# Attention stage: finer interleaving of scores, maxima and weights-times-V across the PE, ACT, DVE and Pool engines

A Trainium2 kernel in raw Bass, reviewed for correctness before it was run.

## The reference

~~~python
import numpy as np
import jax
import jax.numpy as jnp
def _softmax(x, axis=-1):
    return jax.nn.softmax(x, axis=axis)
def _gelu(x):
    return jax.nn.gelu(x, approximate=True)
def _silu(x):
    return jax.nn.silu(x)
def _sigmoid(x):
    return jax.nn.sigmoid(x)
def _layernorm(x, axis=-1, eps=1e-05):
    m = jnp.mean(x, axis=axis, keepdims=True)
    v = jnp.var(x, axis=axis, keepdims=True)
    return (x - m) / jnp.sqrt(v + eps)
def _scatter_add(tgt, idx, src, axis=0):
    return tgt.at[idx].add(src)
def _segment_sum(src, seg, n):
    return jax.ops.segment_sum(src, seg, n)
kernel_name = 'mk_early_fusion_embed_d1_tok_img768_r4_34a771'
def setup_inputs(seed: int=0):
    np.random.seed(seed)
    _w = jnp.asarray
    def _rec_inputs():
        import jax
        import jax.numpy as jnp
        _rk = jax.random.key(seed)
        x = -0.000222058 + 0.999998 * jax.random.normal(jax.random.fold_in(_rk, 1), (8, 3, 518, 518), jnp.float32)
        x_txt = jax.random.randint(jax.random.fold_in(_rk, 51), (8, 32), 0, 12564, jnp.int32)
        return (x, x_txt)
    x, x_txt = _rec_inputs()
    def _L0_tok_setup():
        import jax, jax.numpy as jnp
        import numpy as np
        from jax import lax
        HIDDEN = 192
        C_IN = 3
        PATCH = 16
        SIDE = 32
        NUM_PATCHES = SIDE * SIDE
        def _position_ids(nb_h, nb_w):
            boundaries = np.arange(1.0 / SIDE, 1.0, 1.0 / SIDE, dtype=np.float32)
            frac_h = np.arange(0.0, 1.0 - 1e-06, 1.0 / nb_h, dtype=np.float32)
            frac_w = np.arange(0.0, 1.0 - 1e-06, 1.0 / nb_w, dtype=np.float32)
            bh = np.searchsorted(boundaries, frac_h, side='right')
            bw = np.searchsorted(boundaries, frac_w, side='right')
            return jnp.asarray((bh[:, None] * SIDE + bw).reshape(-1), dtype=jnp.int32)
        key = jax.random.key(seed)
        k1, k2, k3 = jax.random.split(key, 3)
        pixel_values = jax.random.normal(k1, (32, C_IN, 128, 128), dtype=jnp.float32)
        conv_w = jax.random.normal(k2, (HIDDEN, C_IN, PATCH, PATCH), dtype=jnp.float32) * 0.02
        conv_b = jnp.zeros((HIDDEN,), dtype=jnp.float32)
        pos_table = jax.random.normal(k3, (NUM_PATCHES, HIDDEN), dtype=jnp.float32) * 0.02
        return {'pixel_values': pixel_values, 'conv_w': conv_w, 'conv_b': conv_b, 'pos_table': pos_table}
    _L0_tok_all = _L0_tok_setup()
    _L0_tok_in = {k: v for k, v in _L0_tok_all.items() if k in ('conv_w', 'conv_b', 'pos_table')}
    del _L0_tok_all
    def _L0_txt_setup():
        import jax, jax.numpy as jnp
        import numpy as np
        VOCAB = 50257
        EMBED_DIM = 192
        key = jax.random.key(seed)
        k1, k2 = jax.random.split(key)
        x = jax.random.randint(k1, (8, 512), 0, VOCAB, dtype=jnp.int64 if jax.config.jax_enable_x64 else jnp.int32)
        weight = jax.random.normal(k2, (EMBED_DIM, VOCAB), dtype=jnp.float32)
        return {'x': x, 'weight': weight}
    _L0_txt_all = _L0_txt_setup()
    _L0_txt_in = {k: v for k, v in _L0_txt_all.items() if k in ('weight',)}
    del _L0_txt_all
    def _L0_attn_setup():
        import jax, jax.numpy as jnp
        import numpy as np
        B, S, D, DC, H = (4, 512, 192, 96, 12)
        HD = DC // H
        key = jax.random.key(seed)
        ks = jax.random.split(key, 8)
        std = 0.02
        return {'hidden_states': jax.random.normal(ks[0], (B, S, D), dtype=jnp.float32), 'W_attn': jax.random.normal(ks[1], (D, 3 * D), dtype=jnp.float32) * std, 'b_attn': jnp.zeros((3 * D,), dtype=jnp.float32), 'P_q': jax.random.normal(ks[2], (D, DC), dtype=jnp.float32) * std, 'P_k': jax.random.normal(ks[3], (D, DC), dtype=jnp.float32) * std, 'P_v': jax.random.normal(ks[4], (D, DC), dtype=jnp.float32) * std, 'W_back': jax.random.normal(ks[5], (DC, D), dtype=jnp.float32) * std, 'W_proj': jax.random.normal(ks[6], (D, D), dtype=jnp.float32) * std, 'b_proj': jnp.zeros((D,), dtype=jnp.float32)}
    _L0_attn_all = _L0_attn_setup()
    _L0_attn_in = {k: v for k, v in _L0_attn_all.items() if k in ('W_attn', 'b_attn', 'P_q', 'P_k', 'P_v', 'W_back', 'W_proj', 'b_proj')}
    del _L0_attn_all
    def _L0_ffn_setup():
        import jax, jax.numpy as jnp
        import numpy as np
        EMBED_DIM = 192
        FF_MULT = 4
        HIDDEN = EMBED_DIM * FF_MULT
        BATCH, SEQ = (32, 256)
        EPS = 1e-06
        def rmsnorm(x, g):
            return x * jax.lax.rsqrt(jnp.mean(x * x, axis=-1, keepdims=True) + EPS) * g
        def act_quant(x):
            scale = 127.0 / jnp.clip(jnp.max(jnp.abs(x), axis=-1, keepdims=True), 1e-05, None)
            return jnp.clip(jnp.round(x * scale), -128.0, 127.0) / scale
        def weight_quant(w):
            scale = 1.0 / jnp.clip(jnp.mean(jnp.abs(w)), 1e-05, None)
            return jnp.clip(jnp.round(w * scale), -1.0, 1.0) / scale
        def bitlinear(x, w, g):
            xn = rmsnorm(x, g)
            xq = xn + jax.lax.stop_gradient(act_quant(xn) - xn)
            wq = w + jax.lax.stop_gradient(weight_quant(w) - w)
            return jnp.einsum('bsd,fd->bsf', xq, wq)
        key = jax.random.key(seed)
        k1, k2, k3 = jax.random.split(key, 3)
        x = jax.random.normal(k1, (BATCH, SEQ, EMBED_DIM), dtype=jnp.float32)
        w1 = jax.random.normal(k2, (HIDDEN, EMBED_DIM), dtype=jnp.float32) * 0.02
        w2 = jax.random.normal(k3, (EMBED_DIM, HIDDEN), dtype=jnp.float32) * 0.02
        g1 = jnp.ones((EMBED_DIM,), dtype=jnp.float32)
        g2 = jnp.ones((HIDDEN,), dtype=jnp.float32)
        return {'x': x, 'w1': w1, 'g1': g1, 'w2': w2, 'g2': g2}
    _L0_ffn_all = _L0_ffn_setup()
    _L0_ffn_in = {k: v for k, v in _L0_ffn_all.items() if k in ('w1', 'g1', 'w2', 'g2')}
    del _L0_ffn_all
    return {'x': x, 'x_txt': x_txt, 'L0_tok_conv_w': _L0_tok_in['conv_w'], 'L0_tok_conv_b': _L0_tok_in['conv_b'], 'L0_tok_pos_table': _L0_tok_in['pos_table'], 'L0_txt_weight': _L0_txt_in['weight'], 'L0_attn_W_attn': _L0_attn_in['W_attn'], 'L0_attn_b_attn': _L0_attn_in['b_attn'], 'L0_attn_P_q': _L0_attn_in['P_q'], 'L0_attn_P_k': _L0_attn_in['P_k'], 'L0_attn_P_v': _L0_attn_in['P_v'], 'L0_attn_W_back': _L0_attn_in['W_back'], 'L0_attn_W_proj': _L0_attn_in['W_proj'], 'L0_attn_b_proj': _L0_attn_in['b_proj'], 'L0_ffn_w1': _L0_ffn_in['w1'], 'L0_ffn_g1': _L0_ffn_in['g1'], 'L0_ffn_w2': _L0_ffn_in['w2'], 'L0_ffn_g2': _L0_ffn_in['g2']}
def reference(x, x_txt, L0_tok_conv_w, L0_tok_conv_b, L0_tok_pos_table, L0_txt_weight, L0_attn_W_attn, L0_attn_b_attn, L0_attn_P_q, L0_attn_P_k, L0_attn_P_v, L0_attn_W_back, L0_attn_W_proj, L0_attn_b_proj, L0_ffn_w1, L0_ffn_g1, L0_ffn_w2, L0_ffn_g2):
    import jax
    import jax.numpy as jnp
    def _L0_tok_ref(pixel_values, conv_w, conv_b, pos_table):
        import jax, jax.numpy as jnp
        import numpy as np
        from jax import lax
        HIDDEN = 192
        C_IN = 3
        PATCH = 16
        SIDE = 32
        NUM_PATCHES = SIDE * SIDE
        def _position_ids(nb_h, nb_w):
            boundaries = np.arange(1.0 / SIDE, 1.0, 1.0 / SIDE, dtype=np.float32)
            frac_h = np.arange(0.0, 1.0 - 1e-06, 1.0 / nb_h, dtype=np.float32)
            frac_w = np.arange(0.0, 1.0 - 1e-06, 1.0 / nb_w, dtype=np.float32)
            bh = np.searchsorted(boundaries, frac_h, side='right')
            bw = np.searchsorted(boundaries, frac_w, side='right')
            return jnp.asarray((bh[:, None] * SIDE + bw).reshape(-1), dtype=jnp.int32)
        B, _, H, W = pixel_values.shape
        nb_h, nb_w = (H // PATCH, W // PATCH)
        patches = lax.conv_general_dilated(pixel_values, conv_w, window_strides=(PATCH, PATCH), padding='VALID', dimension_numbers=('NCHW', 'OIHW', 'NCHW'))
        patches = patches + conv_b[None, :, None, None]
        embeddings = patches.reshape(B, HIDDEN, nb_h * nb_w).transpose(0, 2, 1)
        pos_ids = _position_ids(nb_h, nb_w)
        pos_emb = pos_table[pos_ids]
        return embeddings + pos_emb[None, :, :]
    def _L0_txt_ref(x, weight):
        import jax, jax.numpy as jnp
        import numpy as np
        VOCAB = 50257
        EMBED_DIM = 192
        return jnp.take(weight.T, x, axis=0)
    def _L0_attn_ref(hidden_states, W_attn, b_attn, P_q, P_k, P_v, W_back, W_proj, b_proj):
        import jax, jax.numpy as jnp
        import numpy as np
        B, S, D, DC, H = (4, 512, 192, 96, 12)
        HD = DC // H
        b, s, _ = hidden_states.shape
        qkv = hidden_states @ W_attn + b_attn
        q, k, v = jnp.split(qkv, 3, axis=-1)
        q = q @ P_q
        k = k @ P_k
        v = v @ P_v
        split = lambda t: t.reshape(b, s, H, HD).transpose(0, 2, 1, 3)
        qh, kh, vh = (split(q), split(k), split(v))
        scores = jnp.einsum('bhqd,bhkd->bhqk', qh, kh) / jnp.sqrt(jnp.float32(HD))
        causal = jnp.tril(jnp.ones((s, s), dtype=scores.dtype))
        scores = scores * causal + -10000.0 * (1.0 - causal)
        weights = jax.nn.softmax(scores, axis=-1)
        ctx = jnp.einsum('bhqk,bhkd->bhqd', weights, vh)
        ctx = ctx.transpose(0, 2, 1, 3).reshape(b, s, DC)
        out = ctx @ W_back
        out = out @ W_proj + b_proj
        return out
    def _L0_ffn_ref(x, w1, g1, w2, g2):
        import jax, jax.numpy as jnp
        import numpy as np
        EMBED_DIM = 192
        FF_MULT = 4
        HIDDEN = EMBED_DIM * FF_MULT
        BATCH, SEQ = (32, 256)
        EPS = 1e-06
        def rmsnorm(x, g):
            return x * jax.lax.rsqrt(jnp.mean(x * x, axis=-1, keepdims=True) + EPS) * g
        def act_quant(x):
            scale = 127.0 / jnp.clip(jnp.max(jnp.abs(x), axis=-1, keepdims=True), 1e-05, None)
            return jnp.clip(jnp.round(x * scale), -128.0, 127.0) / scale
        def weight_quant(w):
            scale = 1.0 / jnp.clip(jnp.mean(jnp.abs(w)), 1e-05, None)
            return jnp.clip(jnp.round(w * scale), -1.0, 1.0) / scale
        def bitlinear(x, w, g):
            xn = rmsnorm(x, g)
            xq = xn + jax.lax.stop_gradient(act_quant(xn) - xn)
            wq = w + jax.lax.stop_gradient(weight_quant(w) - w)
            return jnp.einsum('bsd,fd->bsf', xq, wq)
        h = jax.nn.gelu(bitlinear(x, w1, g1), approximate=False)
        return bitlinear(h, w2, g2)
    h = _L0_tok_ref(x, L0_tok_conv_w, L0_tok_conv_b, L0_tok_pos_table)
    h = jnp.concatenate([h, _L0_txt_ref(x_txt, L0_txt_weight)], axis=1)
    h = h + _L0_attn_ref(_layernorm(h, axis=-1), L0_attn_W_attn, L0_attn_b_attn, L0_attn_P_q, L0_attn_P_k, L0_attn_P_v, L0_attn_W_back, L0_attn_W_proj, L0_attn_b_proj)
    h = h + _L0_ffn_ref(_layernorm(h, axis=-1), L0_ffn_w1, L0_ffn_g1, L0_ffn_w2, L0_ffn_g2)
    return h
_drawn_inputs = setup_inputs
def setup_inputs(seed=0):
    import zlib
    import numpy as np
    out = dict(_drawn_inputs(seed))
    spreads = {'L0_tok_conv_b': (0.0, 0.1),
     'L0_attn_b_attn': (0.0, 0.8),
     'L0_attn_b_proj': (0.0, 0.8),
     'L0_ffn_g1': (1.0, 0.6),
     'L0_ffn_g2': (1.0, 0.6)}
    factors = {'L0_attn_W_attn': 8.0,
     'L0_attn_P_q': 8.0,
     'L0_attn_P_k': 8.0,
     'L0_attn_P_v': 8.0,
     'L0_attn_W_back': 8.0,
     'L0_attn_W_proj': 8.0}
    for name, (base, spread) in spreads.items():
        noise = np.random.default_rng([zlib.crc32(name.encode()), seed]).standard_normal(out[name].shape)
        drawn = base * np.exp(spread * noise) if base else spread * noise
        out[name] = jnp.asarray(drawn.astype(out[name].dtype))
    for name, factor in factors.items():
        out[name] = (out[name] * factor).astype(out[name].dtype)
    return out
~~~

## The kernel before

This version passed the check below.

Parts that the change does not touch are left out, as marked.

~~~python
from contextlib import ExitStack
import concourse.bass as bass
import numpy as np
from concourse import mybir
F32 = mybir.dt.float32
BF16 = mybir.dt.bfloat16
F16 = mybir.dt.float16
I32 = mybir.dt.int32
ALU = mybir.AluOpType
ACT = mybir.ActivationFunctionType
AX_X = mybir.AxisListType.X
P = 128
B, C_IN, IMG, PATCH = 8, 3, 518, 16
SIDE = IMG // PATCH
NPATCH = SIDE * SIDE
NTXT = 32
S = NPATCH + NTXT
D, DC, H = 192, 96, 12
HD = DC // H
DH = D // 2
DFF = 768
KC = C_IN * PATCH * PATCH
KT = KC // P
NT = NPATCH // P
NTT = NT + 1
GRP = 4
W = GRP * P
HALVES = NT // GRP
NGRP = B * HALVES
TXT_TILES = B * NTXT // P
NPART = 6
KROWS = NPART * HD
MROW = 64
KALL = MROW + 4
EXP_SHIFT = 10.375
VW = HD + 1
VP = 3
TOK = B * S
CT = TOK // P
FT = DFF // P
UPW = DFF // 2
NEG = -1.0e30
MAGIC = 1.5 * 2.0 ** 23
LN_EPS, RMS_EPS, Q_EPS = 1e-5, 1e-6, 1e-5
PARTS_Q = (0, 1, 2, 0, 1, 0)
PARTS_K = (0, 0, 0, 1, 1, 2)
def s2_chunks(j):
    left = S - P * j
    n = -(-left // 512)
    w = -(-left // (n * 32)) * 32
    return [(c * w, min(w, left - c * w)) for c in range(n)]
ORDER = range(NT, -1, -1)
CHUNKS = [(j, a, w) for j in ORDER for a, w in s2_chunks(j)]
NS2 = len(CHUNKS)
DONE_AT = [max(n for n, c in enumerate(CHUNKS) if c[0] == j) + 1 for j in range(NTT)]
POFF = [sum(S - P * i for i in range(j)) for j in range(NTT)]
PCOLS = POFF[NT] + NTXT
S1_USES = [(i, 0, P * (i + 1)) for i in range(NT)] + [(NT, 0, NPATCH), (NT, NPATCH, NTXT)]
NS1 = len(S1_USES)
S1_AT = [2, 1, 1, 1, 1, 1, 1, 2]
RUNS = [(0, 512), (512, 512), (NPATCH, NTXT)]
POOL_CHUNKS = [n for n in range(NS2) if n % 3 == 2 and n < NS2 - 3]
DVE_CHUNKS = [n for n in range(NS2) if n not in POOL_CHUNKS]
BEHIND = 1
AV_OUT_AT = 2
AV_START = 3
def low_counts(n):
    back = 0 if n >= 0 else 1
    last = n + back * NS2
    return [sum(c <= last for c in chunks) - back * len(chunks) for chunks in (DVE_CHUNKS, POOL_CHUNKS)]
HEADS = B * H
CR = H * VW
RING2, RING3, RING5 = 2, 3, 5
CONSTANTS = 7
NSETUP = 16
SUM_STEPS = 11 + NT + 2
WEIGHT_STEPS = SUM_STEPS + 16
FIRST, SECOND = 11, 9
NORM = 6
def early_fusion_kernel(nc, xT, idx, conv_w, conv_b, pos, emb, w_attn, p_q, p_k, p_v, w_back, w_proj, b_proj,
                        sum_rows, row_of_ones, w1, g1, w2, g2, out):
    q_dram = nc.dram_tensor("q_stacked", (B * DC, NPART, S), BF16, kind="Internal").ap()
    k_dram = nc.dram_tensor("k_stacked", (B * DC, NPART, S), BF16, kind="Internal").ap()
    v_dram = nc.dram_tensor("v_tiles", (B, H, P, NTT, VW, VP), BF16, kind="Internal").ap()
    c_dram = nc.dram_tensor("context", (HEADS, VW * VP, S), F32, kind="Internal").ap()
    h_dram = nc.dram_tensor("embedded", (B, S, D), F32, kind="Internal").ap()
    h2_dram = nc.dram_tensor("attended", (TOK, D), F32, kind="Internal").ap()
    with ExitStack() as ctx:
        def sb(name, shape, dt=F32):
            return ctx.enter_context(nc.sbuf_tensor(name, shape, dt))
        def sem(name):
            return ctx.enter_context(nc.semaphore(name))
        psum = ctx.enter_context(nc.psum_tensor("psum", [P, 8, 512], F32))
        identf = sb("identf", [P, P])
        ident = sb("ident", [P, P], BF16)
        tri = sb("tri", [P, P], BF16)
        ones = sb("ones", [P, P])
        halfneg = sb("halfneg", [P, GRP])
        idx_sb = sb("idx_sb", [P, TXT_TILES], I32)
# ... lines 100 to 131 left out
        vrest = sb("vrest", [P, GRP, H, HD])
        qs = sb("qs", [P, RING3, S], BF16)
        ks = sb("ks", [P, RING3, S], BF16)
        vs = sb("vs", [P, RING3, NTT, VW * VP], BF16)
        w32 = sb("w32", [P, RING5, 512])
# ... lines 137 to 150 left out
        def region(*shape):
# ... lines 152 to 155 left out
            flat = shared[:, at:at + size]
            return flat.rearrange("p (r c) -> p r c", r=shape[0]) if len(shape) > 1 else flat
        hC = region(RING3, D)
        gl = region(RING3, DFF)
# ... lines 160 to 188 left out
        parts_step, parts_ready = sem("parts_step"), sem("parts_ready")
        s2_done, exp_done = sem("s2_done"), sem("exp_done")
        maxT_done, maxT_in = sem("maxT_done"), sem("maxT_in")
        av_read = sem("av_read")
        lo_by_dve, lo_by_pool, av_step = sem("lo_by_dve"), sem("lo_by_pool"), sem("av_step")
        av_stored = [sem(f"av_stored{i}") for i in range(RING3)]
        batch_loaded = [sem("batch_loaded0"), sem("batch_loaded1")]
# ... lines 196 to 208 left out
        block = ctx.enter_context(nc.Block())
        def own_wait(eng):
            eng.sem_inc(waits_met, 1)
        def stage_c(eng, first, second):
            first(0, 0, 0)
            with eng.Fori(0, CT // RING3 - 1) as i:
                for k in range(RING3):
                    first(i * RING3 + k + 1, (k + 1) % RING3, i + (k + 1) // RING3)
                    second(i * RING3 + k, k, i)
            for t in range(CT - RING3, CT):
                if t < CT - 1:
                    first(t + 1, (t + 1) % RING3, (t + 1) // RING3)
                second(t, t % RING3, t // RING3)
        def stage_b(head_step, eng):
            for k in range(RING3):
                head_step(k, k, 0, k == 0, False)
            with eng.Fori(1, HEADS // RING3 - 1) as i:
                for k in range(RING3):
# ... lines 227 to 231 left out
        def v_psum(tiles):
            return vP[:, 0:tiles, :].rearrange("p t (h c) -> p t h c", h=H)
        def low_part(eng, n, j, a, w):
            rows = P if j < NT else NTXT
            cols = slice(POFF[j] + a, POFF[j] + a + w)
# ... lines 237 to 254 left out
        def _(sp):
# ... lines 256 to 332 left out
            for k in range(RING3):
                load_head(k, k)
            def head_io(seq, k, lap, first, last):
                sp.wait_ge(av_read, seq + 2)
                for r, (q0, w) in enumerate(RUNS):
# ... lines 338 to 352 left out
            def store_batch(b, k, more):
                for t in range(NTT):
                    rows = P if t < NT else NTXT
                    sp.wait_ge(h2_ready, b * NTT + t + 1 + RING3)
                    sp.dma_start(h2_dram[bass.ds(b * S + t * P, rows), :],
# ... lines 358 to 362 left out
            with sp.Fori(0, B // RING2 - 1) as i:
                for k in range(RING2):
                    store_batch(i * RING2 + k, k, True)
            for k in range(RING2):
                store_batch(B - RING2 + k, k, False)
            for k in range(RING3):
                sp.wait_ge(h2_stored[k], 16 * (1 + B * NTT // RING3))
# ... lines 370 to 386 left out
        def _(pool):
            for s, n in ((h_ready, RING2), (h_stored[0], 16), (h_stored[1], 16), (zT_done, 1), (zT_copied, 2), (v_done, 1),
                         (rest_ready, 2), (v_copied, 1), (qk_stored, 16 * 2 * NPART), (v_stored, 16),
                         (s1_read, RING2), (maxT_in, 2), (exp_done, RING3), (av_read, 1), *((q, 48) for q in av_stored), (av_step, NTT),
                         (lo_by_dve, RING5), (lo_by_pool, RING5), (sums_done, 3), (rden_ready, 3), (cxn_ready, 3), (proj_done, NTT), (h2_ready, RING3), *((q, 16) for q in h2_stored),
                         *((q, 16) for q in out_stored), (x1T_done, 1), (x1T_copied, 1), (gelu_done, 1), (x2T_done, 1),
                         (x2T_copied, 1), (second_step, SECOND)):
                pool.sem_inc(s, n)
            nc.gpsimd.memset(ident[:], 0.0).then_inc(const_step, 1)
            nc.gpsimd.memset(identf[:], 0.0).then_inc(const_step, 1)
            nc.gpsimd.memset(tri[:], 0.0).then_inc(const_step, 1)
            nc.gpsimd.memset(halfneg[:], -0.5).then_inc(const_step, 1)
            pool.wait_ge(const_step, 4)
            nc.gpsimd.affine_select(out=ident[:], in_=ident[:], compare_op=ALU.not_equal, fill=1.0, base=0,
                                    pattern=[[-1, P]], channel_multiplier=1).then_inc(const_step, 1)
            nc.gpsimd.affine_select(out=identf[:], in_=identf[:], compare_op=ALU.not_equal, fill=1.0, base=0,
                                    pattern=[[-1, P]], channel_multiplier=1).then_inc(const_step, 1)
            nc.gpsimd.affine_select(out=tri[:], in_=tri[:], compare_op=ALU.is_ge, fill=NEG, base=0,
                                    pattern=[[1, P]], channel_multiplier=-1).then_inc(const_step, 1)
            pool.wait_ge(idx_loaded, 16)
# ... lines 407 to 410 left out
            def rstd_group(g, tiles):
                pool.wait_ge(aggr_done, g + 1)
                own_wait(pool)
                nc.gpsimd.tensor_scalar(veA[:, 0:tiles], mvA[:, 0:tiles, 1], LN_EPS, None, ALU.add
                                        ).then_inc(eps_added, 1)
# ... lines 416 to 420 left out
            rstd_group(NGRP, TXT_TILES)
            def low_parts(seq, k, lap, first, last):
                for m, n in enumerate(POOL_CHUNKS):
                    j, a, w = CHUNKS[n]
                    pool.wait_ge(exp_done, seq * NS2 + n + 1 + RING3)
                    low_part(nc.gpsimd, n, j, a, w).then_inc(lo_by_pool, 1)
            stage_b(low_parts, pool)
            def sum_parts(b, k, lap):
# ... lines 429 to 436 left out
            def norm_first(t, k, lap):
# ... lines 438 to 441 left out
                pool.wait_ge(first_step, t * FIRST + 2)
                own_wait(pool)
                link(1, nc.gpsimd.tensor_scalar(s[:, 0:1], mvC[:, 1:2], LN_EPS, None, ALU.add))
                link(2, nc.gpsimd.tensor_tensor(s[:, 1:2], s[:, 0:1], halfneg[:, 0:1], ALU.pow))
                link(3, nc.gpsimd.tensor_tensor(s[:, 2:3], mvC[:, 1:2], s[:, 1:2], ALU.mult))
                link(4, nc.gpsimd.tensor_tensor(s[:, 3:4], s[:, 2:3], s[:, 1:2], ALU.mult))
                own_wait(pool)
                link(5, nc.gpsimd.tensor_scalar(s[:, 4:5], s[:, 3:4], RMS_EPS, None, ALU.add))
                nc.gpsimd.tensor_tensor(s[:, 5:6], s[:, 4:5], halfneg[:, 0:1], ALU.pow).then_inc(norm_step, 1)
            def norm_second(t, k, lap):
# ... lines 452 to 455 left out
                pool.wait_ge(second_step, t * SECOND + SECOND + 1)
                own_wait(pool)
                nc.gpsimd.tensor_scalar(s[:, 11:12], s[:, 10:11], 1.0 / DFF, RMS_EPS, ALU.mult, ALU.add
                                        ).then_inc(rms2_step, 1)
# ... lines 460 to 463 left out
        def _(act):
# ... lines 465 to 471 left out
                for which in range(2):
                    act.wait_ge(qk_done, g * 2 + which + 1)
                    nc.scalar.copy(split[:, which, 0, 0:cols], qkP[which][:, 0:cols]).then_inc(hi_ready, 1)
                act.wait_ge(v_done, g + 2)
                act.wait_ge(v_stored, g * 16 + 16)
                nc.scalar.copy(v_part(0, tiles), v_psum(tiles)).then_inc(vhi_ready, 1)
            act.wait_ge(weights_step, WEIGHT_STEPS)
            with act.Fori(0, NGRP) as g:
                group_a(g, GRP)
            group_a(NGRP, TXT_TILES)
            def maxima_in(seq, k):
                act.wait_ge(maxT_done, seq * 2 + 1)
                nc.scalar.copy(qs[MROW:MROW + 3, k, 0:NPATCH], s1P[0][MROW:MROW + 3, :]).then_inc(maxT_in, 1)
                act.wait_ge(maxT_done, seq * 2 + 2)
                nc.scalar.copy(qs[MROW:MROW + 3, k, NPATCH:S], s1P[1][MROW:MROW + 3, 0:NTXT]).then_inc(maxT_in, 1)
            def av_out(seq, k, lap):
                act.wait_ge(av_step, seq * NTT + NTT + NTT)
                act.wait_ge(av_stored[k], lap * 48 + 48)
                nc.scalar.copy(av[:, k, :], avP).then_inc(av_read, 1)
            def exps(seq, k, lap, first, last):
                for n, (j, a, w) in enumerate(CHUNKS):
                    rows = P if j < NT else NTXT
                    cols = slice(POFF[j] + a, POFF[j] + a + w)
                    act.wait_ge(s2_done, seq * NS2 + n + 1)
                    d, p = low_counts(n - RING5)
                    act.wait_ge(lo_by_dve, seq * len(DVE_CHUNKS) + d + RING5)
                    act.wait_ge(lo_by_pool, seq * len(POOL_CHUNKS) + p + RING5)
                    nc.scalar.activation(w32[0:rows, n % RING5, 0:w], s2P[n % RING3][0:rows, 0:w], ACT.Exp)
                    if a == 0:
                        act.wait_ge(av_step, seq * NTT + NT - j + 1)
                    nc.scalar.activation(whi[0:rows, cols], s2P[n % RING3][0:rows, 0:w], ACT.Exp).then_inc(exp_done, 1)
                    if n == AV_OUT_AT and not first:
                        av_out(seq - 1, (k - 1) % RING3, lap if k else lap - 1)
                if not last:
                    maxima_in(seq + 1, (k + 1) % RING3)
                else:
                    av_out(seq, k, lap)
            act.wait_ge(weights_step, WEIGHT_STEPS)
            maxima_in(0, 0)
            stage_b(exps, act)
            def up_first(t, k, lap):
                act.wait_ge(x1T_done, t + 2)
                nc.scalar.copy(x1T[:], x1TP).then_inc(x1T_copied, 1)
                act.wait_ge(up_done, t + 1)
                act.wait_ge(first_step, t * FIRST + FIRST)
                nc.scalar.activation(gl[:, k, :].rearrange("p (a f) -> p a f", a=2), upP, ACT.Gelu,
                                     scale=stC[:, k, 13:14]).then_inc(gelu_done, 1)
            def down_second(t, k, lap):
                act.wait_ge(x2T_done, t + 2)
                nc.scalar.copy(x2T[:], x2TP).then_inc(x2T_copied, 1)
            stage_c(act, up_first, down_second)
        @block.vector
        def _(dve):
            count = [0]
            def link(ins):
                count[0] += 1
                ins.then_inc(weights_step, 1)
                dve.wait_ge(weights_step, count[0])
            for ap, value in ((ones[:], 1.0), (zT[DH:DH + 1, 1, :], 1.0), (vA[:, :, :, HD, 0], 1.0),
                              (vA[:, :, :, HD, 1], 0.0), (vA[:, :, :, HD, 2], 0.0), (psum[:, 7, :], 0.0),
                              (qs[32:MROW], 0.0), (qs[MROW:96], EXP_SHIFT), (ks[32:MROW], 0.0), (ks[MROW:96], 1.0),
                              (nmax[:], 0.0)):
                link(nc.vector.memset(ap, value))
            dve.wait_ge(setup_loaded, 16 * NSETUP)
            for t in range(NT):
                link(nc.vector.tensor_tensor(posb[:, t, :], posb[:, t, :], convb[:], ALU.add))
            link(nc.vector.tensor_reduce(wsum[0:DH, 0:1], w1f[:].rearrange("p a f -> p (a f)"), AX_X, ALU.add,
                                         apply_absolute_value=True))
            link(nc.vector.tensor_reduce(wsum[:, 1:2], w2f[:].rearrange("p a f -> p (a f)"), AX_X, ALU.add,
                                         apply_absolute_value=True))
            assert count[0] == SUM_STEPS
            dve.wait_ge(folded, 1)
            for m in range(3):
                factor = HD ** -0.5 if m == 0 else 1.0
                for a in range(2):
                    link(nc.vector.tensor_scalar(wqkv[0:DH + a, a, m, :], foldP[a][0:DH + a, m, :], factor, None, ALU.mult))
# ... lines 548 to 550 left out
            link(nc.vector.tensor_scalar(wdq[:], wscale[:], 1.0 / 127.0, None, ALU.mult))
            for n, (wf, wq, rows) in enumerate(((w1f, w1q, DH), (w2f, w2q, P))):
                link(nc.vector.tensor_scalar(wf[:], wf[:], winv[0:rows, n:n + 1], 1.0, ALU.mult, ALU.min))
                link(nc.vector.tensor_scalar(wf[:], wf[:], -1.0, MAGIC, ALU.max, ALU.add))
                link(nc.vector.tensor_scalar(wq[:], wf[:], MAGIC, None, ALU.subtract))
            assert count[0] == WEIGHT_STEPS
            def group_a(b, half, tiles, text):
                g = b * HALVES + half
                n0 = g * GRP
                for t in range(tiles):
                    if text:
# ... lines 562 to 564 left out
                        nc.vector.tensor_copy(hA[:, half, t, :], txt[:, t, :]).then_inc(h_ready, 1)
                    else:
                        if t == 0:
                            dve.wait_ge(h_stored[half], b * 16 + 16)
# ... lines 569 to 574 left out
                for t in range(tiles):
                    dve.wait_ge(stats_done, n0 + t + 1)
                    own_wait(dve)
                    last = nc.vector.bn_aggr(mvA[:, t, :], bnA[:, t, :])
                last.then_inc(aggr_done, 1)
# ... lines 580 to 596 left out
                nc.vector.tensor_tensor(vrest[:, 0:tiles], v_psum(tiles), v_part(0, tiles), ALU.subtract
                                        ).then_inc(vrest_ready, 1)
                dve.wait_ge(vrest_ready, g + 1)
                nc.vector.tensor_copy(v_part(1, tiles), vrest[:, 0:tiles]).then_inc(vmid_ready, 1)
                dve.wait_ge(vmid_ready, g + 1)
                nc.vector.tensor_tensor(v_part(2, tiles), vrest[:, 0:tiles], v_part(1, tiles), ALU.subtract
                                        ).then_inc(v_copied, 1)
            with dve.Fori(0, B) as b:
                for half in range(HALVES):
                    group_a(b, half, GRP, False)
            group_a(B, 0, TXT_TILES, True)
            def maxima(seq, uses):
                for u in uses:
                    i, k0, w = S1_USES[u]
                    rows = P if i < NT else NTXT
                    col = i + (k0 > 0)
                    dve.wait_ge(s1_done, seq * NS1 + u + 1)
                    nc.vector.tensor_reduce(nmax[0:rows, col:col + 1], s1P[u % RING2][0:rows, 0:w], AX_X, ALU.max,
                                            negate=True).then_inc(s1_read, 1)
            def split_maxima(seq):
                dve.wait_ge(s1_read, seq * NS1 + NS1 + RING2)
                nc.vector.tensor_tensor(nmax[0:NTXT, NT:NTT], nmax[0:NTXT, NT:NTT], nmax[0:NTXT, NTT:NTT + 1], ALU.min
                                        ).then_inc(parts_step, 1)
                dve.wait_ge(parts_step, seq * 4 + 1)
                nc.vector.tensor_copy(nmparts[:, :, 0], nmax[:, 0:NTT]).then_inc(parts_step, 1)
                dve.wait_ge(parts_step, seq * 4 + 2)
                nc.vector.tensor_tensor(nmrest[:], nmax[:, 0:NTT], nmparts[:, :, 0], ALU.subtract).then_inc(parts_step, 1)
                dve.wait_ge(parts_step, seq * 4 + 3)
                nc.vector.tensor_copy(nmparts[:, :, 1], nmrest[:]).then_inc(parts_step, 1)
                dve.wait_ge(parts_step, seq * 4 + 4)
                nc.vector.tensor_tensor(nmparts[:, :, 2], nmrest[:], nmparts[:, :, 1], ALU.subtract
                                        ).then_inc(parts_ready, 1)
            def weights_and_maxima(seq, k, lap, first, last):
                u, done = 0, 0
                for step_n, j in enumerate(ORDER):
                    if not last and step_n < len(S1_AT):
                        maxima(seq + 1, range(u, u + S1_AT[step_n]))
                        u += S1_AT[step_n]
                        if u == NS1:
                            split_maxima(seq + 1)
                    for n in DVE_CHUNKS:
                        jj, a, w = CHUNKS[n]
                        if jj == j:
                            dve.wait_ge(exp_done, seq * NS2 + n + 1 + RING3)
                            low_part(nc.vector, n, j, a, w).then_inc(lo_by_dve, 1)
            maxima(0, range(NS1))
            split_maxima(0)
            stage_b(weights_and_maxima, dve)
            def normalise(b, k, lap):
                for c in range(3):
                    n = b * 3 + c
                    cols = slice(c * (S // 3), (c + 1) * (S // 3))
                    dve.wait_ge(sums_done, n + 1 + 3)
                    nc.vector.reciprocal(rden[:, cols], sumsP[c]).then_inc(rden_ready, 1)
                    dve.wait_ge(rden_ready, n + 1 + 3)
                    if c == 0:
                        dve.wait_ge(proj_done, b * NTT + NTT)
                    nc.vector.tensor_tensor(cxn[0:CR, cols], cxs[:, cols], rden[:, cols], ALU.mult
                                            ).then_inc(cxn_ready, 1)
                for t in range(NTT):
                    n = b * NTT + t
                    rows = P if t < NT else NTXT
                    dve.wait_ge(proj_done, n + 1 + NTT)
                    dve.wait_ge(h2_stored[t % RING3], (b * (NTT // RING3) + t // RING3) * 16 + 16)
                    nc.vector.tensor_tensor(h2B[0:rows, t % RING3, :], projP[t % RING3][0:rows], hB[0:rows, k, t, :], ALU.add
                                            ).then_inc(h2_ready, 1)
            with dve.Fori(0, B // RING2) as i:
                for k in range(RING2):
                    dve.wait_ge(batch_loaded[k], i * 48 + 48)
                    normalise(i * RING2 + k, k, i)
            def quant_first(t, k, lap):
                s, h = stC[:, k, :], hC[:, k, :]
                base = t * FIRST
                def link(m, ins):
                    ins.then_inc(first_step, 1)
                    dve.wait_ge(first_step, base + m)
                dve.wait_ge(hC_loaded[k], lap * 16 + 16)
                link(1, nc.vector.bn_stats(bnC[:], h))
                own_wait(dve)
                nc.vector.bn_aggr(mvC[:], bnC[:]).then_inc(first_step, 1)
                dve.wait_ge(norm_step, t * NORM + 2)
                link(3, nc.vector.tensor_scalar(uC, h, mvC[:, 0:1], s[:, 1:2], ALU.subtract, ALU.mult))
                link(4, nc.vector.tensor_tensor(uC, uC, g1b[:], ALU.mult))
                link(5, nc.vector.tensor_reduce(s[:, 6:7], uC, AX_X, ALU.max, apply_absolute_value=True))
                dve.wait_ge(norm_step, t * NORM + NORM)
                link(6, nc.vector.tensor_scalar(s[:, 7:8], s[:, 6:7], s[:, 5:6], Q_EPS, ALU.mult, ALU.max))
# ... lines 683 to 689 left out
            def quant_second(t, k, lap):
# ... lines 691 to 698 left out
                dve.wait_ge(scaled, t + 1)
                link(2, nc.vector.tensor_reduce(s[:, 14:15], uF, AX_X, ALU.max, apply_absolute_value=True))
                dve.wait_ge(rms2_step, t * 2 + 2)
                link(3, nc.vector.tensor_scalar(s[:, 15:16], s[:, 14:15], s[:, 12:13], Q_EPS, ALU.mult, ALU.max))
# ... lines 703 to 715 left out
        def _(pe):
            mm = nc.tensor.matmul
            pe.wait_ge(setup_loaded, 16 * NSETUP)
            for a in range(2):
                for m in range(3):
                    for jj in range(2):
                        mm(foldP[a][0:DH + a, m, :], wat[:, 2 * m + jj, a * DH:a * DH + DH + a], pqkv[:, 2 * m + jj, :],
                           start=jj == 0, stop=jj == 1)
            for jj in range(2):
                mm(woutP, wbt[:, jj, :], wpj[:, jj, :], start=jj == 0, stop=jj == 1)
            pe.wait_ge(weights_step, SUM_STEPS)
            mm(wsumP[:, 0:1], ones[0:DH, :], wsum[0:DH, 0:1], start=True, stop=True)
            mm(wsumP[:, 1:2], ones[:], wsum[:, 1:2], start=True, stop=True).then_inc(folded, 1)
            pe.wait_ge(weights_step, WEIGHT_STEPS)
            pe.wait_ge(const_step, CONSTANTS)
            def group_a(g, half, lap, tiles):
                n0 = g * GRP
                if half is not None:
                    pe.wait_ge(x_loaded[half], lap * 16 + 16)
                    for t in range(tiles):
                        pe.wait_ge(h_ready, n0 + t + 1)
                        for k in range(KT):
                            last = mm(convP[t % RING2], xt[:, half, k, t * P:t * P + P], convw[:, k, :],
                                      start=k == 0, stop=k == KT - 1)
                        last.then_inc(conv_done, 1)
# ... lines 741 to 748 left out
                for which in range(2):
                    pe.wait_ge(rest_ready, g * 2 + which + 1)
                    for a in range(2):
                        last = mm(qkP[which][:, 0:cols], wqkv[0:DH + a, a, which, :], zT[0:DH + a, a, 0:cols],
                                  start=a == 0, stop=a == 1)
                    last.then_inc(qk_done, 1)
                pe.wait_ge(v_copied, g + 1)
                for t in range(tiles):
                    for a in range(2):
                        last = mm(vP[:, t, :], zT[0:DH + a, a, t * P:t * P + P], wqkv[0:DH + a, a, 2, :],
                                  start=a == 0, stop=a == 1)
                last.then_inc(v_done, 1)
# ... lines 761 to 764 left out
            def row_scores(seq, par, u):
                i, k0, w = S1_USES[u]
                rows = P if i < NT else NTXT
                place = s1P[u % RING2]
                pe.wait_ge(s1_read, seq * NS1 + u + 1)
                if u < RING2:
                    pe.wait_ge(maxT_in, seq * 2 + u + 1)
                if rows < P:
                    own_wait(pe)
                diag = P * i - k0 if i < NT or k0 else None
                for c in range(0, w, 512):
                    cw = min(512, w - c)
                    last = mm(place[0:rows, c:c + cw], qs[0:KROWS, par, P * i:P * i + rows],
                              ks[0:KROWS, par, k0 + c:k0 + c + cw], start=True, stop=True, skip_group_check=True)
                    if diag is not None and c <= diag < c + cw:
                        last = mm(place[0:rows, diag:diag + rows], tri[0:rows, 0:rows], ident[0:rows, 0:rows],
                                  start=False, stop=True, skip_group_check=True)
                last.then_inc(s1_done, 1)
            def maxima_as_rows(seq):
                pe.wait_ge(parts_ready, seq + 1)
                for t in range(NT):
                    last = mm(s1P[0][MROW:MROW + 3, P * t:P * t + P], nmparts[:, t, :], ident[:], start=True, stop=True)
                last.then_inc(maxT_done, 1)
                mm(s1P[1][MROW:MROW + 3, 0:NTXT], nmparts[0:NTXT, NT, :], ident[0:NTXT, 0:NTXT], start=True, stop=True
                   ).then_inc(maxT_done, 1)
            def times_v(seq, k, j):
                d, p = low_counts(DONE_AT[j] - 1)
                pe.wait_ge(lo_by_dve, seq * len(DVE_CHUNKS) + d + RING5)
                pe.wait_ge(lo_by_pool, seq * len(POOL_CHUNKS) + p + RING5)
                keys = P if j < NT else NTXT
                if j == NT:
                    pe.wait_ge(av_read, seq + 1)
                    own_wait(pe)
                for r, (q0, w) in enumerate(RUNS):
                    lo = max(P * j, q0)
                    if lo >= q0 + w:
                        continue
                    cols = slice(POFF[j] + lo - P * j, POFF[j] + q0 + w - P * j)
                    opening = j == (q0 + w - 1) // P
                    for part in (whi, wlo):
                        last = mm(avP[32 * r:32 * r + VW * VP, lo - q0:w], vs[0:keys, k, j, :], part[0:keys, cols],
                                  start=opening and part is whi, stop=True, skip_group_check=True)
                return last
            def scores_and_products(seq, k, lap, first, last):
                nxt = (k + 1) % RING3
                pe.wait_ge(maxT_in, seq * 2 + 2 + 2)
                if not last:
                    pe.wait_ge(qkv_loaded[nxt], (lap + (k + 1) // RING3) * 64 + 64)
                n, u = 0, 0
                for step_n, j in enumerate(ORDER):
                    keys = P if j < NT else NTXT
                    for a, w in s2_chunks(j):
                        place = s2P[n % RING3]
                        pe.wait_ge(exp_done, seq * NS2 + n + 1)
                        if keys < P:
                            own_wait(pe)
                        done = mm(place[0:keys, 0:w], ks[0:KALL, k, P * j:P * j + keys],
                                  qs[0:KALL, k, P * j + a:P * j + a + w], start=True, stop=True, skip_group_check=True)
                        if a == 0:
                            done = mm(place[0:keys, 0:keys], ident[0:keys, 0:keys], tri[0:keys, 0:keys],
                                      start=False, stop=True, skip_group_check=True)
                        done.then_inc(s2_done, 1)
                        n += 1
                    if not last and step_n < len(S1_AT):
                        for _ in range(S1_AT[step_n]):
                            row_scores(seq + 1, nxt, u)
                            u += 1
                    if step_n == BEHIND and not first:
                        times_v(seq - 1, (k - 1) % RING3, 0).then_inc(av_step, 1)
                    if step_n >= AV_START:
                        for jj in ORDER[0 if step_n == AV_START else step_n - 1:step_n]:
                            times_v(seq, k, jj).then_inc(av_step, 1)
                if not last:
                    maxima_as_rows(seq + 1)
                else:
                    times_v(seq, k, 0).then_inc(av_step, 1)
            pe.wait_ge(qkv_loaded[0], 64)
            for u in range(NS1):
                row_scores(0, 0, u)
            maxima_as_rows(0)
            stage_b(scores_and_products, pe)
            def project(b, k, lap):
                pe.wait_ge(cxs_step, b * 2 + 2)
                for c in range(3):
                    n = b * 3 + c
                    pe.wait_ge(rden_ready, n + 1)
                    mm(sumsP[c], sumrow[:], cxs[:, c * (S // 3):(c + 1) * (S // 3)], start=True, stop=True
                       ).then_inc(sums_done, 1)
                pe.wait_ge(cxn_ready, b * 3 + 3 + 3)
                for t in range(NTT):
                    n = b * NTT + t
                    rows = P if t < NT else NTXT
                    pe.wait_ge(h2_ready, n + 1)
                    mm(projP[t % RING3][0:rows], cxn[:, P * t:P * t + rows], wout[:], start=True, stop=True
                       ).then_inc(proj_done, 1)
            with pe.Fori(0, B // RING2) as i:
                for k in range(RING2):
                    project(i * RING2 + k, k, i)
            pe.wait_ge(h2_ready, B * NTT + RING3)
            def up_first(t, k, lap):
                pe.wait_ge(first_step, t * FIRST + FIRST - 1)
                pe.wait_ge(x1T_copied, t + 1)
                for a in range(2):
                    last = nc.tensor.transpose(x1TP[:, a, :], xqC[:, a * DH:a * DH + DH], ident[:])
                last.then_inc(x1T_done, 1)
                pe.wait_ge(gelu_done, t + 1)
                pe.wait_ge(x1T_copied, t + 2)
                for half in range(2):
                    for a in range(2):
                        last = mm(upP[:, half, :], x1T[:, a, :], w1q[:, a, half * UPW:half * UPW + UPW],
                                  start=a == 0, stop=a == 1)
                last.then_inc(up_done, 1)
            def down_second(t, k, lap):
                pe.wait_ge(second_step, t * SECOND + SECOND + 7)
                pe.wait_ge(x2T_copied, t + 1)
                for f in range(FT):
                    last = nc.tensor.transpose(x2TP[:, f, :], xqF[:, f * P:f * P + P], ident[:])
                last.then_inc(x2T_done, 1)
                pe.wait_ge(x2T_copied, t + 2)
                for f in range(FT):
                    last = mm(downP, x2T[:, f, :], w2q[:, f, :], start=f == 0, stop=f == FT - 1)
                last.then_inc(down_done, 1)
            stage_c(pe, up_first, down_second)
def kernel(**inputs):
# ... lines 889 to 923 left out
    }
    nc = bacc.Bacc("TRN2", target_bir_lowering=False, num_devices=1)
    args = [nc.dram_tensor(f"in_{name}", x.shape, mybir.dt.from_np(x.dtype), kind="ExternalInput").ap()
            for name, x in arrays.items()]
    args.append(nc.dram_tensor("out_tokens", (TOK, D), F32, kind="ExternalOutput").ap())
# ... lines 929 to 937 left out
~~~

## The change

The attention stage used to schedule side work per key tile. It now schedules that work per score chunk, using tables that say which row-score uses, `times_v` tiles and ACT copies follow which of the 15 chunks. Two `times_v` tiles of each head are deferred into the next head, and the next head's maxima are copied in before the last exponential. More of the low-part subtractions go to Pool, alternating with DVE, so that no engine waits long for another.

~~~diff
--- before.py
+++ after.py
@@ -56,15 +56,16 @@
 POFF = [sum(S - P * i for i in range(j)) for j in range(NTT)]
 PCOLS = POFF[NT] + NTXT
 S1_USES = [(i, 0, P * (i + 1)) for i in range(NT)] + [(NT, 0, NPATCH), (NT, NPATCH, NTXT)]
 NS1 = len(S1_USES)
-S1_AT = [2, 1, 1, 1, 1, 1, 1, 2]
+S1_AFTER = {0: (0, 1), 1: (2,), 2: (3,), 3: (4,), 5: (5,), 6: (6,), 8: (7,), 10: (8, 9)}
+BEHIND_AFTER = {0: (1,), 2: (0,)}
+AV_AFTER = {5: (8, 7, 6), 7: (5,), 9: (4,), 11: (3,), 14: (2,)}
+AV_OUT_AT = 3
+MAXIMA_IN_AT = 13
 RUNS = [(0, 512), (512, 512), (NPATCH, NTXT)]
-POOL_CHUNKS = [n for n in range(NS2) if n % 3 == 2 and n < NS2 - 3]
+POOL_CHUNKS = [n for n in range(NS2) if n % 2 == 0 and 0 < n < NS2 - 1]
 DVE_CHUNKS = [n for n in range(NS2) if n not in POOL_CHUNKS]
-BEHIND = 1
-AV_OUT_AT = 2
-AV_START = 3
 def low_counts(n):
     back = 0 if n >= 0 else 1
     last = n + back * NS2
     return [sum(c <= last for c in chunks) - back * len(chunks) for chunks in (DVE_CHUNKS, POOL_CHUNKS)]
@@ -501,11 +502,11 @@
                         act.wait_ge(av_step, seq * NTT + NT - j + 1)
                     nc.scalar.activation(whi[0:rows, cols], s2P[n % RING3][0:rows, 0:w], ACT.Exp).then_inc(exp_done, 1)
                     if n == AV_OUT_AT and not first:
                         av_out(seq - 1, (k - 1) % RING3, lap if k else lap - 1)
-                if not last:
-                    maxima_in(seq + 1, (k + 1) % RING3)
-                else:
+                    if n == MAXIMA_IN_AT and not last:
+                        maxima_in(seq + 1, (k + 1) % RING3)
+                if last:
                     av_out(seq, k, lap)
             act.wait_ge(weights_step, WEIGHT_STEPS)
             maxima_in(0, 0)
             stage_b(exps, act)
@@ -626,20 +627,18 @@
                 dve.wait_ge(parts_step, seq * 4 + 4)
                 nc.vector.tensor_tensor(nmparts[:, :, 2], nmrest[:], nmparts[:, :, 1], ALU.subtract
                                         ).then_inc(parts_ready, 1)
             def weights_and_maxima(seq, k, lap, first, last):
-                u, done = 0, 0
-                for step_n, j in enumerate(ORDER):
-                    if not last and step_n < len(S1_AT):
-                        maxima(seq + 1, range(u, u + S1_AT[step_n]))
-                        u += S1_AT[step_n]
-                        if u == NS1:
+                for n in range(NS2 + 1):
+                    uses = S1_AFTER.get(n, ())
+                    if not last:
+                        maxima(seq + 1, uses)
+                        if NS1 - 1 in uses:
                             split_maxima(seq + 1)
-                    for n in DVE_CHUNKS:
-                        jj, a, w = CHUNKS[n]
-                        if jj == j:
-                            dve.wait_ge(exp_done, seq * NS2 + n + 1 + RING3)
-                            low_part(nc.vector, n, j, a, w).then_inc(lo_by_dve, 1)
+                    if n - 1 in DVE_CHUNKS:
+                        j, a, w = CHUNKS[n - 1]
+                        dve.wait_ge(exp_done, seq * NS2 + n + RING3)
+                        low_part(nc.vector, n - 1, j, a, w).then_inc(lo_by_dve, 1)
             maxima(0, range(NS1))
             split_maxima(0)
             stage_b(weights_and_maxima, dve)
             def normalise(b, k, lap):
@@ -809,36 +808,33 @@
                 nxt = (k + 1) % RING3
                 pe.wait_ge(maxT_in, seq * 2 + 2 + 2)
                 if not last:
                     pe.wait_ge(qkv_loaded[nxt], (lap + (k + 1) // RING3) * 64 + 64)
-                n, u = 0, 0
-                for step_n, j in enumerate(ORDER):
+                for n, (j, a, w) in enumerate(CHUNKS):
                     keys = P if j < NT else NTXT
-                    for a, w in s2_chunks(j):
-                        place = s2P[n % RING3]
-                        pe.wait_ge(exp_done, seq * NS2 + n + 1)
-                        if keys < P:
-                            own_wait(pe)
-                        done = mm(place[0:keys, 0:w], ks[0:KALL, k, P * j:P * j + keys],
-                                  qs[0:KALL, k, P * j + a:P * j + a + w], start=True, stop=True, skip_group_check=True)
-                        if a == 0:
-                            done = mm(place[0:keys, 0:keys], ident[0:keys, 0:keys], tri[0:keys, 0:keys],
-                                      start=False, stop=True, skip_group_check=True)
-                        done.then_inc(s2_done, 1)
-                        n += 1
-                    if not last and step_n < len(S1_AT):
-                        for _ in range(S1_AT[step_n]):
+                    place = s2P[n % RING3]
+                    pe.wait_ge(exp_done, seq * NS2 + n + 1)
+                    if keys < P:
+                        own_wait(pe)
+                    done = mm(place[0:keys, 0:w], ks[0:KALL, k, P * j:P * j + keys],
+                              qs[0:KALL, k, P * j + a:P * j + a + w], start=True, stop=True, skip_group_check=True)
+                    if a == 0:
+                        done = mm(place[0:keys, 0:keys], ident[0:keys, 0:keys], tri[0:keys, 0:keys],
+                                  start=False, stop=True, skip_group_check=True)
+                    done.then_inc(s2_done, 1)
+                    if not last:
+                        for u in S1_AFTER.get(n, ()):
                             row_scores(seq + 1, nxt, u)
-                            u += 1
-                    if step_n == BEHIND and not first:
-                        times_v(seq - 1, (k - 1) % RING3, 0).then_inc(av_step, 1)
-                    if step_n >= AV_START:
-                        for jj in ORDER[0 if step_n == AV_START else step_n - 1:step_n]:
-                            times_v(seq, k, jj).then_inc(av_step, 1)
-                if not last:
-                    maxima_as_rows(seq + 1)
-                else:
-                    times_v(seq, k, 0).then_inc(av_step, 1)
+                        if n == NS2 - 1:
+                            maxima_as_rows(seq + 1)
+                    if not first:
+                        for jj in BEHIND_AFTER.get(n, ()):
+                            times_v(seq - 1, (k - 1) % RING3, jj).then_inc(av_step, 1)
+                    for jj in AV_AFTER.get(n, ()):
+                        times_v(seq, k, jj).then_inc(av_step, 1)
+                if last:
+                    for jj in (1, 0):
+                        times_v(seq, k, jj).then_inc(av_step, 1)
             pe.wait_ge(qkv_loaded[0], 64)
             for u in range(NS1):
                 row_scores(0, 0, u)
             maxima_as_rows(0)
~~~

## The check

The check is the build for the chip, then a run in the instruction-level simulator with its race detector on. The run must end, and the outputs must be finite and agree with the reference within bounds. The ways it can end:

A. it passes
B. a data race: two accesses to the same memory (SBUF, PSUM or DRAM) that nothing orders, a PSUM bank conflict among them
C. a semaphore race: a wait that different increments can meet, or an increment or clear that is not ordered with a wait and can change what the wait sees
D. deadlock or hang: instructions wait on each other for ever, whether the build finds the cycle, the simulator stops, or the run times out
E. NaN or inf turns up in an output or on the way
F. wrong values: finite, but they differ from the reference by more than the check allows
G. a read of memory that was never written or still holds another tile's data, or an access out of bounds
H. the build refuses the kernel: no space, an operand or instruction that the hardware rules do not allow, or a check of the builder such as low-precision accumulation
I. the chip stops the program with an error

## The review, before the run

**Numbers.** S=1056, NT=8 and NTT=9. `CHUNKS` maps n=0..3 to j=8,7,6,5, then 4,5→4, 6,7→3, 8,9→2, 10,11→1 and 12,13,14→0. So NS2=15 and `DONE_AT` for j=8..0 is 1,2,3,4,6,8,10,12,15. `POOL_CHUNKS` becomes {2,4,6,8,10,12} (6 chunks) and `DVE_CHUNKS` {0,1,3,5,7,9,11,13,14} (9 chunks). 15 divides by RING3 and RING5, so slot phases hold across heads.

**Deadlock through the earlier `maxima_in` (least trusted).**
- After chunk 13, ACT waits `maxT_done`, which PE raises in `maxima_as_rows(seq + 1)` at n=14.
- PE's chunk 14 waits `exp_done >= seq*15+15`. With three initial credits that means exp 11, which is already issued.
- `maxima_as_rows` needs `parts_ready`, which DVE raises at its n=10. By then DVE has needed only low(7) and the row scores PE issues at n=10.
- PE reaches n=10 after `times_v` j=4, which needs lows ≤5. DVE does low(5) at its n=6.
- Nothing in this chain needs exp 14. It closes.

**Row scores against maxima (`s1P`, two slots).** Use u needs maxima u-2 read.
- u=4 at PE n=3 needs maxima 2 (DVE n=1).
- u=5 at n=5 needs maxima 3 (DVE n=2).
- u=6 at n=6 needs maxima 4 (DVE n=3), and u=7 at n=8 needs maxima 5 (DVE n=5).
- u=8,9 at n=10 need maxima 6 and 7 (DVE n=6, 8).
- The DVE lows ahead of each of these use exps that PE has already fed. Uses 0..9 occur once each in `S1_AFTER`, and `NS1 - 1 in uses` fires once.
- Reuse of `s1P` after the transposed maxima is still held by `maxT_in`.

**`times_v` order and counts.** A middle head issues `BEHIND_AFTER` (1, then 0 of the previous head), then 8,7,6 | 5 | 4 | 3 | 2.
- The sequence per head stays 8..0, nine `av_step` increments. The last head adds `(1, 0)`.
- ACT's gate `seq * NTT + NT - j + 1` relies on exactly this order. At head 1, j=2 needs 16 and head 0 gives 9+7=16. j=1 needs 17, raised at PE n=0, long before ACT's chunk 10.
- The lows required at PE n=5, 7, 9, 11 and 14 go up to 2, 3, 5, 7 and 9. DVE reaches each without needing a later PE step.

**avP bank.** `av_out(seq-1)` runs at ACT n=3 and waits for all nine products, the last at PE n=2. PE's next write, j=8 at n=5, waits `av_read >= seq+1`. Read and write are ordered both ways. The accumulation order and the opening `start` flags are unchanged.

**w32, whi, wlo.** ACT's slot wait uses `low_counts(n - RING5)`, which follows the new lists. For seq=0, n=0 it asks 9-count 5-3=2 and pool count 5-1=4, both under the five credits. Rewriting `whi` or `wlo` follows `av_step`, and PE raised that only after both low counts, so Pool and DVE readers are covered transitively.

**DVE loop index.** `range(NS2 + 1)` with chunk `n - 1` covers 0..14. The wait `seq * NS2 + n + RING3` equals (n-1)+1+RING3, and `low_part` gets `n - 1`, so the ring slot is right.

**qs, vs, nmparts.**
- `maxima_in` writes slot `nxt`, rows 64..66. Row scores read rows 0..47, and the current head's scores read slot k.
- vs slot k-1 remains live for the deferred j=1 and 0. The SP side of `head_io` waits `av_read, seq + 2`, which follows those products.
- `nmparts` is rewritten only after a later `s1_done`, which PE raises after the earlier `maxima_as_rows`.

**First and last heads.** No deferred products at first. No row scores, maxima or `maxima_in` at last. `av_out(seq)` still ends ACT's work.

**Build and numerics.** The same instruction forms appear on the same engines, and Pool already ran `low_part`. No new shapes or dtypes. The removed names have no visible remaining use, though some lines are not shown.

Chances: A 0.92, B 0.02, C 0.015, D 0.025, E 0.002, F 0.008, G 0.003, H 0.005, I 0.002.

Forecast: A

## The result

The version passed the check.

## Why

The run ended, the race detector was quiet and the outputs agreed with the reference. No variant was run, so every slip named below is not run.

**ACT's earlier wait on PE.** In ACT's order, `maxima_in` comes after exp 13 and before exp 14. In PE's order, `maxima_as_rows` comes after score chunk 14 and before the product from `AV_AFTER[14]`.
- Chunk 14 waits `exp_done >= seq * NS2 + 15`. Pool's three credits reduce that to twelve exps of this head, so exp 11 is the last one needed. ACT has issued it.
- `parts_ready` comes from DVE at its n=10, where the last DVE low part before `split_maxima` is low(7).
- `MAXIMA_IN_AT = 10` would have deadlocked: ACT would wait for PE's rows, and PE's chunk 14 would wait for exp 11.

**Row scores, maxima and low parts.** PE issues uses 8 and 9 at n=10. DVE takes `maxima` for them at its n=10 and only then does low(9).
- The tile j=2 needs lows up to 9 (`DONE_AT[2] - 1`), and it is placed at n=14.
- At n=9 it would have hung: PE would wait for low(9) before issuing use 8, while DVE would wait for use 8 before doing low(9).

**The avP bank.** `av_out(seq - 1)` follows exp 3 and waits for nine products. PE's last of these is the tile j=0 at n=2 in `BEHIND_AFTER`. PE's first new write is j=8 at n=5, behind `pe.wait_ge(av_read, seq + 1)`.
- Placing j=8 at n=2 would have made PE wait for ACT's copy after exp 3, which needs chunk 3, later in PE's order.
- The order within `(8, 7, 6)` matters too. Only j=8 carries the `av_read` wait, and it opens the third run. With 7 first, the write would pass ahead of the wait and the later `start` would discard its share of that run. The Trainium skill's PSUM page says that such a first matmul clears the written bits of its bank and quadrants and overwrites the elements it writes; for j=8 these are all 32 columns of the third run.

**The `av_step` counts.** ACT's gate `seq * NTT + NT - j + 1` counts products and does not name them. The tables keep the sequence 8 to 0 and nine increments per head. At head 1, j=2 asks for 16, which is nine credits plus seven products from head 0. The two deferred tiles are also covered by `av_out` at exp 3, which comes before the exps of j=1 and j=0 in ACT's order.

**The split of the low parts.** `POOL_CHUNKS` has six entries and `DVE_CHUNKS` nine, covering 0 to 14 once. `low_counts` and all the `len(...)` multipliers derive from the lists. DVE's loop is `range(NS2 + 1)`, so chunk 14 is done at n=15. `range(NS2)` would have left `lo_by_dve` one short per head: a low part of the next head could then have met PE's wait for the j=0 product too early, and with the shortfall growing by one per head the waits of later heads could not have been met.

**Ring slots.** Fifteen chunks divide by three and by five, so `n % RING3` and `n % RING5` stay in phase from head to head.

**Not settled.** The pass does not show that the new schedule is faster. The SP loads and the body of `low_part` are partly left out above; they are unchanged, and the version before passed with them.

## On a chip

The Trainium skill's SBUF page says that a DVE instruction with two SBUF inputs and a GpSimd instruction that reads SBUF block each other, so alternating the low parts between DVE and Pool may gain less time than the tables suggest; whether `low_part` has that form is in lines left out above. The code orders the reviewed PSUM sharing by semaphores, so no fault on a chip is expected there, but nothing shown was run on one.

## The review in hindsight

The forecast was right. The deciding step was the chain for `maxima_in`: chunk 14 "waits `exp_done >= seq*15+15`. With three initial credits that means exp 11, which is already issued." Subtracting Pool's credits and comparing with `MAXIMA_IN_AT = 13` closes the most dangerous new wait. Tracing `parts_ready` back to low(7) closes its other branch.

One weak spot is the line "DVE reaches each without needing a later PE step", which covers the five `times_v` placements without giving the DVE steps; the needed lows are listed in the sentence before it. The conclusion holds. Each placement has such a floor; for low(9), DVE does it only after the maxima of uses 8 and 9, so the tile j=2 must not be placed before PE's n=10.

For the `whi` gate, the review leaned on the product order alone. For j=1 and j=0 the nine-product wait in `av_out` is a second guard.

## What to carry to other kernels

When work is moved between steps of several in-order engines, write each engine's order side by side and trace every moved wait back to its producer, subtracting initial credits, until the chain ends in work already issued. Check which items on a helper engine stand in front of the awaited one, because an unrelated wait there can close a cycle. Where a semaphore counts items without naming them, check that a new table keeps both the number and the order per trip, and that counts derived from lists follow the new lists.
